# Arrival signalling for the first layer's gathers moved to per-step semaphores relayed by the sync engine, with an earlier release of the second layer's gathers

A Trainium2 kernel in raw Bass, reviewed for correctness before it was run.

## The reference

~~~python
import numpy as np
import jax
import jax.numpy as jnp
def _softmax(x, axis=-1):
    return jax.nn.softmax(x, axis=axis)
def _gelu(x):
    return jax.nn.gelu(x, approximate=True)
def _silu(x):
    return jax.nn.silu(x)
def _sigmoid(x):
    return jax.nn.sigmoid(x)
def _layernorm(x, axis=-1, eps=1e-05):
    m = jnp.mean(x, axis=axis, keepdims=True)
    v = jnp.var(x, axis=axis, keepdims=True)
    return (x - m) / jnp.sqrt(v + eps)
def _scatter_add(tgt, idx, src, axis=0):
    return tgt.at[idx].add(src)
def _segment_sum(src, seg, n):
    return jax.ops.segment_sum(src, seg, n)
kernel_name = 'mk_gnn_resnorm_d2_gnn_r8_e57a64'
def setup_inputs(seed: int=0):
    np.random.seed(seed)
    _w = jnp.asarray
    def _rec_inputs():
        import jax
        import jax.numpy as jnp
        _gk = jax.random.key(seed)
        x = -0.0005121 + 1.001 * jax.random.normal(jax.random.fold_in(_gk, 1), (12500, 64), jnp.float32)
        src = jax.random.randint(jax.random.fold_in(_gk, 2), (400000,), 0, 12500, jnp.int32)
        dst = jax.random.randint(jax.random.fold_in(_gk, 3), (400000,), 0, 12500, jnp.int32)
        _o = jnp.argsort(dst, stable=True)
        src = src[_o]
        dst = dst[_o]
        return (x, src, dst)
    x, src, dst = _rec_inputs()
    def _L0_gnn_setup():
        import jax, jax.numpy as jnp
        import numpy as np
        N_NODES = 6250
        NEG_SLOPE = 0.01
        key = jax.random.key(seed)
        ks = jax.random.split(key, 5)
        N, E, D = (N_NODES, 100000, 64)
        x = jax.random.normal(ks[0], (N, D), dtype=jnp.float32)
        edge_index = jax.random.randint(ks[1], (2, E), 0, N, dtype=jnp.int64)
        W1 = jax.random.normal(ks[2], (2 * D, D), dtype=jnp.float32) * (1.0 / np.sqrt(2 * D))
        b1 = jnp.zeros((D,), dtype=jnp.float32)
        W2 = jax.random.normal(ks[3], (D, D), dtype=jnp.float32) * (1.0 / np.sqrt(D))
        b2 = jnp.zeros((D,), dtype=jnp.float32)
        return {'x': x, 'edge_index': edge_index, 'W1': W1, 'b1': b1, 'W2': W2, 'b2': b2}
    _L0_gnn_all = _L0_gnn_setup()
    _L0_gnn_in = {k: v for k, v in _L0_gnn_all.items() if k in ('W1', 'b1', 'W2', 'b2')}
    del _L0_gnn_all
    def _L1_gnn_setup():
        import jax, jax.numpy as jnp
        import numpy as np
        DIM = 64
        HEADS = 4
        N_NODES = 6250
        N_EDGES = 100000
        NEG_SLOPE = 0.2
        key = jax.random.key(seed)
        k1, k2, k3, k4, k5 = jax.random.split(key, 5)
        meta_x = jax.random.normal(k1, (N_NODES, DIM), dtype=jnp.float32)
        meta_edge_index = jax.random.randint(k2, (2, N_EDGES), 0, N_NODES, dtype=jnp.int64)
        glorot = float(np.sqrt(2.0 / (DIM + HEADS * DIM)))
        W = jax.random.normal(k3, (DIM, HEADS * DIM), dtype=jnp.float32) * glorot
        att_src = jax.random.normal(k4, (1, HEADS, DIM), dtype=jnp.float32) * glorot
        att_dst = jax.random.normal(k5, (1, HEADS, DIM), dtype=jnp.float32) * glorot
        bias = jnp.zeros((DIM,), dtype=jnp.float32)
        return {'meta_x': meta_x, 'meta_edge_index': meta_edge_index, 'W': W, 'att_src': att_src, 'att_dst': att_dst, 'bias': bias}
    _L1_gnn_all = _L1_gnn_setup()
    _L1_gnn_in = {k: v for k, v in _L1_gnn_all.items() if k in ('W', 'att_src', 'att_dst', 'bias')}
    del _L1_gnn_all
    return {'x': x, 'src': src, 'dst': dst, 'L0_gnn_W1': _L0_gnn_in['W1'], 'L0_gnn_b1': _L0_gnn_in['b1'], 'L0_gnn_W2': _L0_gnn_in['W2'], 'L0_gnn_b2': _L0_gnn_in['b2'], 'L1_gnn_W': _L1_gnn_in['W'], 'L1_gnn_att_src': _L1_gnn_in['att_src'], 'L1_gnn_att_dst': _L1_gnn_in['att_dst'], 'L1_gnn_bias': _L1_gnn_in['bias']}
def reference(x, src, dst, L0_gnn_W1, L0_gnn_b1, L0_gnn_W2, L0_gnn_b2, L1_gnn_W, L1_gnn_att_src, L1_gnn_att_dst, L1_gnn_bias):
    import jax
    import jax.numpy as jnp
    def _L0_gnn_ref(x, edge_index, W1, b1, W2, b2):
        import jax, jax.numpy as jnp
        import numpy as np
        N_NODES = 6250
        NEG_SLOPE = 0.01
        src = edge_index[0]
        dst = edge_index[1]
        x_i = x[dst]
        x_j = x[src]
        msg_in = jnp.concatenate([x_i, x_j - x_i], axis=-1)
        h = jax.nn.leaky_relu(msg_in @ W1 + b1, NEG_SLOPE)
        h = jax.nn.leaky_relu(h @ W2 + b2, NEG_SLOPE)
        out = jax.ops.segment_sum(h, dst, num_segments=x.shape[0])
        return out
    def _L1_gnn_ref(meta_x, meta_edge_index, W, att_src, att_dst, bias):
        import jax, jax.numpy as jnp
        import numpy as np
        DIM = 64
        HEADS = 4
        N_NODES = 6250
        N_EDGES = 100000
        NEG_SLOPE = 0.2
        N = meta_x.shape[0]
        loops = jnp.arange(N, dtype=meta_edge_index.dtype)
        edge = jnp.concatenate([meta_edge_index, jnp.stack([loops, loops])], axis=1)
        src, dst = (edge[0], edge[1])
        x = (meta_x @ W).reshape(N, HEADS, DIM)
        a_src = jnp.sum(x * att_src, axis=-1)
        a_dst = jnp.sum(x * att_dst, axis=-1)
        logits = a_src[src] + a_dst[dst]
        logits = jax.nn.leaky_relu(logits, NEG_SLOPE)
        seg_max = jax.ops.segment_max(logits, dst, num_segments=N)
        ex = jnp.exp(logits - seg_max[dst])
        seg_sum = jax.ops.segment_sum(ex, dst, num_segments=N)
        alpha = ex / (seg_sum[dst] + 1e-16)
        msg = x[src] * alpha[:, :, None]
        out = jax.ops.segment_sum(msg, dst, num_segments=N)
        return out.mean(axis=1) + bias
    edge_index = jnp.stack([src, dst])
    x = _layernorm(x + _L0_gnn_ref(x, edge_index, L0_gnn_W1, L0_gnn_b1, L0_gnn_W2, L0_gnn_b2), axis=-1)
    x = _layernorm(x + _L1_gnn_ref(x, edge_index, L1_gnn_W, L1_gnn_att_src, L1_gnn_att_dst, L1_gnn_bias), axis=-1)
    return x
_drawn_inputs = setup_inputs
def setup_inputs(seed=0):
    import zlib
    import numpy as np
    out = dict(_drawn_inputs(seed))
    spreads = {'L0_gnn_b1': (0.0, 0.1), 'L0_gnn_b2': (0.0, 0.1), 'L1_gnn_bias': (0.0, 0.1)}
    factors = {'L1_gnn_att_src': 4.224, 'L1_gnn_att_dst': 8.0}
    for name, (base, spread) in spreads.items():
        noise = np.random.default_rng([zlib.crc32(name.encode()), seed]).standard_normal(out[name].shape)
        drawn = base * np.exp(spread * noise) if base else spread * noise
        out[name] = jnp.asarray(drawn.astype(out[name].dtype))
    for name, factor in factors.items():
        out[name] = (out[name] * factor).astype(out[name].dtype)
    return out
~~~

## The kernel before

This version passed the check below.

Parts that the change does not touch are left out, as marked.

~~~python
import concourse.bass as bass
from concourse import mybir
from contextlib import ExitStack
N, E, D, H = 12500, 400000, 64, 4
P = 128
NB = -(-N // P)
LAST = N - (NB - 1) * P
TG = 8
GE = TG * P
GS = 8
TS = TG * GS
NT = E // P
NG = -(-E // GE)
NS = -(-NG // GS)
G = NS * GS
T = G * TG
EP = T * P
XW = D + 1 + H
UW = H * (D + 1)
YW = UW + H + 1
BIG = 2.0 ** 100
STEPS = G + NB - 1
AHEAD = 2 * GS - 1
PAST = AHEAD + 1
BF = 3 * D
PADNODE = 1000000
NC = -(-NT // P)
RL = NT - (NC - 1) * P
NU = -(-NC // 4)
NCH = 7
BC = NB // NCH
PAIRS = NB // 2
FOURS = -(-NB // 4)
XCUT = [0, 32, 64, NB]
QCUT = [0, 32, 64, 80, NB]
EPS = 1e-5
def build(nc, x, src, dst, W1, b1, W2, b2, W, att_src, att_dst, bias, out, q_dram, x_dram, srcT_dram,
          dstT_dram, dst_dram):
    f32, i32, bf16 = mybir.dt.float32, mybir.dt.int32, mybir.dt.bfloat16
    ALU, ACT, AX = mybir.AluOpType, mybir.ActivationFunctionType, mybir.AxisListType
    ds = bass.ds
    ctx = ExitStack()
    with ctx:
        def sb(name, shape, dt=f32):
            return ctx.enter_context(nc.sbuf_tensor(name, shape, dt))
        def sem(name):
            return ctx.enter_context(nc.semaphore(name))
# ... lines 48 to 50 left out
        S = sb("S", [P, 4 * TG, P], bf16)
        ST = sb("ST", [P, TG, P], bf16)
        Y = sb("Y", [P, TG, YW])
# ... lines 54 to 99 left out
        pu = ctx.enter_context(nc.psum_tensor("pu", [P, 2 * 512], f32))
        ps = [ctx.enter_context(nc.psum_tensor(f"ps{i}", [P, 512], f32)) for i in range(6)]
# ... lines 102 to 113 left out
        h2 = Yf[:, 3 * TG * D:4 * TG * D]
        h2p = rowX[:, 0:3 * TG * D // 2].bitcast(bf16).rearrange("p (k c) -> p k c", k=3)
        h1T = rowA[:, 0:4 * P].rearrange("p (t e) -> p t e", e=P)
        Sf = S[:, 2 * TG:4 * TG, :].rearrange("p t n -> p (t n)").bitcast(f32).rearrange("p (t n) -> p t n", n=P)
        rows_i = big[:, 0:NC * P].bitcast(i32)
        rows_f = big[:, NC * P:2 * NC * P]
        srcT = big[:, 2 * NC * P:2 * NC * P + T].bitcast(i32)
        dstT = big[:, 2 * NC * P + T:2 * NC * P + 2 * T]
        ln_t = [big[:, c * BC * D:(c + 1) * BC * D].rearrange("p (b d) -> p b d", d=D) for c in range(2)]
        spare = 2 * NC * P + 2 * T
        stT = [big[0:D + 1, spare + 4 * P * k:spare + 4 * P * (k + 1)] for k in range(2)]
        res = [big[:, spare + 4 * P * k:spare + 4 * P * (k + 1)] for k in range(2, 4)]
        xT = [rowA[:, 0:BC // 2 * P], rowX[:, 0:BC // 2 * P]]
        o2 = [Yf[:, k * 512:(k + 1) * 512] for k in range(4)]
        names = "idb b2 b2in load clr wf pad cst idn b_ld bt rows_in rf rt rc q_out t_out d_out".split()
        s = {n: sem("s_" + n) for n in names}
        idx_in = [sem("idx_in0"), sem("idx_in1")]
        dst_in = [sem("dst_in0"), sem("dst_in1")]
        gath = [[sem(f"gath{l}{p}") for p in range(2)] for l in range(2)]
        row_in = sem("row_in")
        fredge_flatd = sem("fredge_flatd")
        gdone = sem("gdone")
        LAGS = [{"rel": 0, "S": 0, "stp0": 0, "stp1": 0, "sts0": 0, "sts1": 0, "z0": 0, "z1": 0, "az0": 0,
                 "az1": 0, "h0": 1, "h1": 1, "htp": 1, "hts": 1, "z2": 1, "az2": 1,
                 "h2": 2, "hi": 2, "rest": 2, "mid": 2, "lo": 3, "U": 3, "us": 4, "acc": 4},
                {"rel": 0, "S": 0, "stp": 0, "sts": 0, "ad": 0, "adx": 1, "zz": 1,
                 "lz": 1, "dw": 1, "w": 1, "sf0": 1, "sf1": 2, "y0": 2, "y1": 2, "U0": 2, "U1": 2, "nz": 3,
                 "nl": 3, "np": 3, "mnew": 3, "dd": 3, "e": 3, "mb": 3, "tm": 3, "old": 3, "acc": 4}]
        L = [{n: sem(f"l{l}_{n}") for n in LAGS[l]} for l in range(2)]
        class Turn:
            def __init__(self, eng, l, sn, r=0, b=0, tail=-1):
                self.eng, self.l, self.sn, self.r, self.b, self.tail = eng, l, sn, r, b, tail
                self.values = {}
            def has(self, lag):
                return lag > self.tail
            def after(self, stage, back):
                if back not in self.values:
                    value = self.sn + (PAST + 1 - back)
                    self.values[back] = value if isinstance(value, int) else self.eng.snap(value)
                self.eng.wait_ge(L[self.l][stage], self.values[back])
        class Past:
            def __init__(self, eng, name, n, top):
                self.eng, self.top = eng, top
                self.regs = [eng.alloc_register(f"{name}{j}") for j in range(n)]
# ... lines 158 to 161 left out
            def push(self, value):
                for a, b in zip(self.regs[::-1], self.regs[-2::-1]):
                    self.eng.reg_mov(a, b)
                self.eng.reg_mov(self.regs[0], value)
        def tails(eng, l, turn):
            for k in range(4):
                turn(Turn(eng, l, STEPS + k, tail=k))
        def prime(eng, l, names):
            for n in names.split():
                eng.sem_inc(L[l][n], PAST - LAGS[l][n])
        spl = sem("split")
        clean = sem("clean")
        dvs = sem("sg_chain")
        sgp, sgv = sem("sg_pe"), sem("sg_dve")
        centred, squared, spread, rooted, normed = [sem(f"ln_{n}") for n in "centred squared spread rooted normed".split()]
        w1_in, w1_ok = sem("w1_in"), sem("w1_ok")
        x1_ok = sem("x1_ok")
        x_in = [sem(f"x_in{k}") for k in range(3)]
        vch = sem("dve_chain")
        tab0 = {n: sem(f"tab0_{n}") for n in "tp tc m p0 r p1 v".split()}
        tab1 = {n: sem(f"tab1_{n}") for n in "tp tc m v".split()}
        fin = {n: sem(f"fin_{n}") for n in "st tp tc m v".split()}
        idle = sem("idle")
        x_out = sem("x_out")
        o_out = sem("o_out")
        block = ctx.enter_context(nc.Block())
        def supers(eng, body):
            with eng.Fori(0, NS // 2) as q:
                body(q * 2, q, 0)
                body(q * 2 + 1, q, 1)
            if NS % 2:
                body(NS - 1, NS // 2, 0)
        def apart(eng):
            eng.sem_inc(idle, 1)
        def steps(eng, l, i, first, turn):
            apart(eng)
            with eng.Fori(0, GS) as r:
                g = i * GS + r
                b0 = eng.snap(first, min_val=0, max_val=NB - 1)
                b1 = eng.value_load(Bt[0:1, ds(g + (AHEAD + 1), 1)], min_val=0, max_val=NB - 1)
                with eng.Fori(b0, b1 + 1) as b:
                    turn(Turn(eng, l, eng.snap(g + b), r, b))
                eng.reg_mov(first, b1)
        def first_block(eng, name):
            first = eng.alloc_register(name)
            eng.reg_mov(first, eng.value_load(Bt[0:1, AHEAD:AHEAD + 1], min_val=0, max_val=NB - 1))
            return first
        @block.sync
        def _(sp):
            xr = x[0:(NB - 1) * P, :].rearrange("(b p) d -> p b d", p=P)
            sp.dma_start(w1[0:D, 0:D], W1[0:D, :]).then_inc(w1_in, 16)
            sp.dma_start(w1[0:D, D:2 * D], W1[D:2 * D, :]).then_inc(w1_in, 16)
            sp.dma_start(w1[D:D + 1, 0:D], b1.rearrange("(a d) -> a d", a=1)).then_inc(w1_in, 16)
            for k in range(3):
                top = min(XCUT[k + 1], NB - 1)
                sp.dma_start(x0[:, XCUT[k]:top, :], xr[:, XCUT[k]:top, :]).then_inc(x_in[k], 16)
            sp.wait_ge(s["clr"], 1)
            sp.dma_start(x0[0:LAST, NB - 1, :], x[(NB - 1) * P:N, :]).then_inc(x_in[2], 16)
            for h in range(2):
# ... lines 221 to 227 left out
            sp.dma_start(attb[:, 1, :], att_dst.rearrange("a h d -> a (h d)").to_broadcast([P, H * D])
                         ).then_inc(s["load"], 16)
            sp.dma_start(dst_dram[0:E].rearrange("(a c) -> a c", a=16),
                         dst.rearrange("(a c) -> a c", a=16)).then_inc(s["d_out"], 16)
            sp.wait_ge(s["pad"], 1)
            sp.dma_start(dst_dram[E:EP].rearrange("(a c) -> a c", a=2),
                         rowD[0:2, 0:(EP - E) // 2]).then_inc(s["d_out"], 16)
            def q_chunk(k):
                sp.wait_ge(tab0["v"], -(-QCUT[k + 1] // 4))
                sp.dma_start(q_dram.rearrange("(b p) d -> p b d", p=P)[:, QCUT[k]:QCUT[k + 1], :],
                             pq[:, 1, QCUT[k]:QCUT[k + 1], :, :].rearrange("p b k d -> p b (k d)")
                             ).then_inc(s["q_out"], 16)
            q_chunk(0)
            q_chunk(1)
            sp.wait_ge(s["rc"], NU)
            sp.dma_start(srcT_dram[:, :], srcT).then_inc(s["t_out"], 16)
            q_chunk(2)
            sp.wait_ge(s["b2"], 1)
            sp.dma_start(b2q[:, :], b2p[0:1, :, :]).then_inc(s["b2in"], 16)
            sp.wait_ge(s["rc"], 2 * NU)
            sp.dma_start(dstT_dram[:, :], dstT).then_inc(s["t_out"], 16)
            q_chunk(3)
            sp.wait_ge(s["t_out"], 32)
            for l in range(2):
                def chunk(i, q, half):
                    sp.wait_ge(gdone, i + (l * NS + 1))
                    sp.dma_start(idx[:, half, :], srcT_dram[:, ds(i * TS, TS)]).then_inc(idx_in[half], 16)
                    sp.wait_ge(fredge_flatd, i + (l * NS + 1))
                    sp.dma_start(dstc[:, half, :], dstT_dram[:, ds(i * TS, TS)]).then_inc(dst_in[half], 16)
                    if l:
                        sp.wait_ge(sgv, i * 4 + 1)
                        for h in range(H):
                            sp.dma_start(rowD[h * GS:(h + 1) * GS, :],
                                         dst_dram[ds(i * (GS * GE), GS * GE)].rearrange("(g e) -> g e", g=GS)
                                         ).then_inc(row_in, 16)
                if l:
                    sp.wait_ge(s["d_out"], 32)
                supers(sp, chunk)
                if l == 0:
                    for c in range(NCH):
                        sp.wait_ge(x1_ok, c + 1)
                        sp.wait_ge(tab1["v"], c + 1)
                        sp.dma_start(x_dram.rearrange("(b p) d -> p b d", p=P)[:, c * BC:(c + 1) * BC, :],
                                     x1[:, c * BC:(c + 1) * BC, :]).then_inc(x_out, 16)
            sp.wait_ge(L[1]["y1"], STEPS + PAST)
            for h in range(H):
                sp.dma_start(wf[(h % 2) * D:(h % 2 + 1) * D, h // 2, :], W[:, h * D:(h + 1) * D]
                             ).then_inc(s["wf"], 16)
            for c in range(NCH):
                sp.wait_ge(normed, NCH + c + 1)
                top = min((c + 1) * BC, NB - 1)
                sp.dma_start(out[c * BC * P:top * P, :].rearrange("(b p) d -> p b d", p=P),
                             x1[:, c * BC:top, 0:D]).then_inc(o_out, 16)
            sp.dma_start(out[(NB - 1) * P:N, :], x1[0:LAST, NB - 1, 0:D]).then_inc(o_out, 16)
            sp.wait_ge(o_out, 16 * (NCH + 1))
        @block.gpsimd
        def _(pool):
            nc.gpsimd.iota(iotaf[:, :], [[1, P]], base=0, channel_multiplier=0,
                           allow_small_or_imprecise_dtypes=True).then_inc(s["cst"], 1)
            nc.gpsimd.iota(blk[:, :], [[P, NB]], base=0, channel_multiplier=0,
                           allow_small_or_imprecise_dtypes=True).then_inc(s["cst"], 1)
            nc.gpsimd.memset(ident[:, :], 0.0).then_inc(s["idn"], 1)
# ... lines 290 to 292 left out
            for l in range(2):
                if l == 0:
                    pool.wait_ge(s["q_out"], 16 * (len(QCUT) - 1))
                    pool.wait_ge(s["bt"], 2)
                    pool.wait_ge(s["t_out"], 32)
                else:
                    pool.wait_ge(x_out, 16 * NCH)
                def gathers(i, q, half):
                    n = q + 1 + (0 if l == 0 else (NS - NS // 2 if half == 0 else NS // 2))
                    pool.wait_ge(idx_in[half], n * 16)
                    def steps_before(r):
                        gone = pool.value_load(Bt[0:1, ds(i * GS + r, 1)], min_val=0, max_val=NB - 1)
                        return pool.snap(i * GS + gone + (r + PAST - AHEAD))
                    free = steps_before(0)
                    for r in range(GS):
                        pool.wait_ge(L[l]["y1" if l else "z1"], free)
                        apart(pool)
                        for t in range(r * TG, r * TG + TG):
                            o = (g1 if l else g0r)[:, half * TS + t, :]
                            nc.gpsimd.indirect_dma_start(
                                o, None, x_dram if l else q_dram,
                                bass.IndirectOffsetOnAxis(ap=idx[:, half, t:t + 1], axis=0)
                            ).then_inc(gath[l][half], 16)
                            if t % TG == TG - 1 and r < GS - 1:
                                free = steps_before(r + 1)
                supers(pool, gathers)
        @block.vector
        def _(dve):
            v = nc.vector
            count = [0]
            def link(ins):
                count[0] += 1
                ins.then_inc(vch, 1)
                dve.wait_ge(vch, count[0])
            link(v.memset(x0[:, NB - 1, :], 0.0))
            link(v.memset(onesb[:, :], 1.0))
            link(v.memset(w2d[:, :], 0.0))
            v.memset(w1[D:D + 1, D:2 * D], 0.0).then_inc(s["clr"], 1)
            v.memset(rowD[:, :], PADNODE).then_inc(s["pad"], 1)
            for k in range(2):
                link(v.memset(stT[k][D:D + 1, :], 1.0))
            link(v.memset(va2[:, :], 0.0))
            link(v.memset(S[:, :, :], 0.0))
            dve.sem_inc(sgv, 1)
            link(v.memset(srcT[:, NT:T], 0))
            link(v.memset(dstT[:, NT:T], float(PADNODE)))
# ... lines 339 to 392 left out
            def onehot(k, half, buf):
                k.after("S", 1)
                v.tensor_scalar(rel[:, :], dstc[:, half, ds(k.r * TG, TG)], blk[:, ds(k.b, 1)], None,
                                ALU.subtract).then_inc(L[k.l]["rel"], 1)
                k.after("rel", 0)
                v.tensor_tensor(S[:, ds(buf, TG), :], iotas[k.l][:, :].unsqueeze(1).to_broadcast([P, TG, P]),
                                rel[:, :].unsqueeze(2).to_broadcast([P, TG, P]),
                                ALU.is_equal).then_inc(L[k.l]["S"], 1)
            blocks = Past(dve, "block", 4, NB - 1)
            def turn0(half):
                m = L[0]
                def turn(k):
                    if k.has(4):
                        k.after("U", 4)
# ... lines 407 to 416 left out
                    if k.has(4):
                        b = blocks.back(4 - max(k.tail, 0))
                        k.after("us", 4)
                        v.tensor_tensor(x0[:, ds(b, 1), :], x0[:, ds(b, 1), :], usum[:, :].unsqueeze(1),
                                        ALU.add).then_inc(m["acc"], 1)
                    if k.has(1):
                        for h in range(2):
# ... lines 424 to 431 left out
                    if k.has(0):
                        blocks.push(k.b)
                return turn
            first0 = first_block(dve, "first0")
            def steps0(i, q, half):
                dve.wait_ge(dst_in[half], (q + 1) * 16)
                steps(dve, 0, i, first0, turn0(half))
                dve.sem_inc(fredge_flatd, 1)
            prime(dve, 0, "rel S h0 h1 h2 rest lo us acc")
            dve.sem_inc(fredge_flatd, 2)
            for n in (2, 4, 5, 6, 7):
                link(v.memset(ps[n][:, :], 0.0))
            link(v.memset(rowX[:, :], 0.0))
            dve.wait_ge(s["b2in"], 16)
            link(v.memset(Y[:, :, :], 0.0))
            dve.sem_inc(clean, 1)
            supers(dve, steps0)
            tails(dve, 0, turn0(0))
            dve.wait_ge(L[0]["acc"], STEPS + PAST)
            link(v.memset(x1[:, :, D:D + 1], 1.0))
            def chunk_of(ap, c):
                return ap[:, c * BC:(c + 1) * BC]
            def centre(y, c, base):
                mm = mean[:, c * BC:(c + 1) * BC]
                link(v.tensor_reduce(mm, y, AX.X, ALU.add))
                link(v.tensor_scalar(mm, mm, 1.0 / D, None, ALU.mult))
                v.tensor_tensor(y, y, mm.unsqueeze(2).to_broadcast([P, BC, D]), ALU.subtract).then_inc(centred, 1)
            def spreads(c, base):
                vv = var[:, c * BC:(c + 1) * BC]
                dve.wait_ge(squared, base + c + 1)
                link(v.tensor_reduce(vv, ln_t[c % 2], AX.X, ALU.add))
                v.tensor_scalar(vv, vv, 1.0 / D, EPS, ALU.mult, ALU.add).then_inc(spread, 1)
            def scale(y, c, base):
                vv = var[:, c * BC:(c + 1) * BC]
                dve.wait_ge(rooted, base + c + 1)
                link(v.reciprocal(vv, vv))
                v.tensor_tensor(y, y, vv.unsqueeze(2).to_broadcast([P, BC, D]), ALU.mult).then_inc(normed, 1)
            def logits(c):
                dve.wait_ge(tab1["m"], c + 1)
                po = ps[6 + c % 2][:, 0:BC * 2 * H].rearrange("p (b e) -> p b e", e=2 * H)
                v.tensor_copy(adst[:, c * BC:(c + 1) * BC, :], po[:, :, H:2 * H])
                v.tensor_copy(x1[:, c * BC:(c + 1) * BC, D + 1:XW], po[:, :, 0:H]).then_inc(tab1["v"], 1)
            centre(chunk_of(x0, 0), 0, 0)
            for c in range(NCH):
# ... lines 476 to 481 left out
            logits(NCH - 1)
            dve.wait_ge(tab1["v"], NCH)
            dve.wait_ge(x1_ok, NCH)
            link(v.tensor_copy(adp[:, :, 0, :], adst[:, :, :]))
            link(v.tensor_tensor(Mx[:, :, :], adst[:, :, :], adp[:, :, 0, :], ALU.subtract))
            link(v.tensor_copy(adp[:, :, 1, :], Mx[:, :, :]))
            link(v.tensor_tensor(adp[:, :, 2, :], Mx[:, :, :], adp[:, :, 1, :], ALU.subtract))
            link(v.tensor_tensor(Mx[:, :, :], x1[:, :, D + 1:XW], adst[:, :, :], ALU.add))
            link(v.scalar_tensor_tensor(Mx[:, :, :], Mx[:, :, :], 0.2, Mx[:, :, :], ALU.mult, ALU.max))
            for h in range(H):
                link(v.tensor_copy(acc[:, :, h, :], x1[:, :, 0:D + 1]))
            dve.wait_ge(x_out, 16 * NCH)
            link(v.tensor_tensor(x1[:, :, 0:D], x1[:, :, 0:D], biasb.unsqueeze(1).to_broadcast([P, NB, D]), ALU.add))
            link(v.memset(S[:, :, :], 0.0))
            link(v.tensor_copy(iotas[1][:, :], iotas[0][:, :]))
            link(v.memset(rowR[:, 0:1], -BIG))
            link(v.memset(rowR[:, GE:GE + 1], -BIG))
            link(v.memset(ps[2][:, :], 0.0))
            link(v.memset(ps[6][:, :], 0.0))
            link(v.memset(ps[7][:, :], 0.0))
            link(v.memset(Y[:, :, :], 0.0))
            link(v.memset(mnew[:, :], 0.0))
            link(v.memset(warm[:, :], 0.0))
            link(v.memset(wb[:, :, :], 0.0))
            link(v.memset(Tm[:, :, :], 0.0))
            prime(dve, 1, "rel S adx zz lz dw y0 y1 nz nl np mnew dd old acc")
            dve.sem_inc(clean, 1)
            def maxima(i, q, half):
                def lk(n, ins):
                    ins.then_inc(dvs, 1)
                    dve.wait_ge(dvs, i * 8 + n)
                dve.wait_ge(gath[1][half], q * (16 * TS) + 16 * TS)
                dve.sem_inc(gdone, 1)
                gt = g1[:, half * TS:(half + 1) * TS, D + 1:XW].rearrange("p (g j) h -> p j h g", j=TG)
                for h in range(H):
                    a = v.tensor_copy(edgeA[:, :, h * GS:(h + 1) * GS], gt[:, :, h, :])
                a.then_inc(sgv, 1)
                dve.wait_ge(row_in, i * (16 * H) + 16 * H)
                lk(1, v.tensor_tensor(rowR[:, 1:GE], rowD[:, 1:GE], rowD[:, 0:GE - 1], ALU.not_equal))
                lk(2, v.tensor_scalar(rowR[:, 1:GE], rowR[:, 1:GE], -BIG, None, ALU.mult))
                dve.wait_ge(sgp, i * 2 + 1)
                for h in range(2):
                    lk(3 + h, v.tensor_tensor_scan(rowF[:, h * 512:h * 512 + 512],
                                                   rowR[:, h * 512:h * 512 + 512], ps[3 + h][0:32, :],
                                                   -BIG if h == 0 else rowF[:, 511:512], ALU.add, ALU.max))
                rowM = rowD[:, :].bitcast(f32)
                v.tensor_tensor_scan(rowM[:, ::-1], rowR[:, 1:GE + 1][:, ::-1], rowF[:, ::-1],
                                     -BIG, ALU.add, ALU.max).then_inc(sgv, 1)
                dve.wait_ge(sgv, i * 4 + 3)
                v.tensor_scalar(rowF[0:GS, :], rowR[0:GS, 1:GE + 1], -1.0, None, ALU.is_lt).then_inc(sgv, 1)
                dve.wait_ge(sgp, i * 2 + 2)
                own = ds(half * TS, TS)
                pm = ps[3][:, 0:TG * 32].rearrange("p (j h g) -> p j h g", j=TG, h=H)
                for h in range(H):
# ... lines 536 to 553 left out
            def turn1(half):
                m = L[1]
                def turn(k):
                    t = max(k.tail, 0)
                    if k.has(2):
# ... lines 559 to 561 left out
                    if k.has(4):
                        ab = acc[:, ds(blocks1.back(4 - t), 1), :, :].rearrange("p b h d -> p (b h) d")
                        k.after("old", 4)
                        k.after("tm", 4)
                        v.tensor_tensor(ab, ab, Tm[:, :, :], ALU.add).then_inc(m["acc"], 1)
                    if k.has(1):
                        here = tiles.back(1)
                        zf = zz[:, :, :, :].rearrange("p a t h -> p (a t h)")
                        k.after("ad", 1)
                        v.tensor_reduce(adx[:, :, :],
                                        ps[2][:, 0:TG * 3 * H].rearrange("p (t k h) -> p t h k", k=3, h=H),
                                        AX.X, ALU.add).then_inc(m["adx"], 1)
                    if k.has(3):
                        b = blocks1.back(3 - t)
# ... lines 576 to 578 left out
                        v.tensor_tensor(nz[:, 0:1, :], ends[:, UW:UW + H].unsqueeze(1), adst[:, ds(b, 1), :],
                                        ALU.add).then_inc(m["nz"], 1)
                    if k.has(1):
                        k.after("adx", 1)
                        v.tensor_tensor(zz[:, 0], g1[:, ds(here, TG), D + 1:XW], adx[:, :, :], ALU.add)
                        v.tensor_tensor(zz[:, 1], edgeM[:, ds(here, TG), :], adx[:, :, :], ALU.add
                                        ).then_inc(m["zz"], 1)
                    if k.has(3):
                        k.after("nz", 3)
                        v.scalar_tensor_tensor(nz[:, 1, :], nz[:, 0, :], 0.2, nz[:, 0, :], ALU.mult, ALU.max
                                               ).then_inc(m["nl"], 1)
                    if k.has(1):
                        k.after("zz", 1)
                        v.scalar_tensor_tensor(lz[:, :, :, :].rearrange("p a t h -> p (a t h)"), zf, 0.2, zf,
                                               ALU.mult, ALU.max).then_inc(m["lz"], 1)
                    if k.has(3):
                        k.after("nl", 3)
                        v.scalar_tensor_tensor(nz[:, 2, :], ends[:, UW + H:YW].to_broadcast([P, H]), -BIG,
                                               nz[:, 1, :], ALU.add, ALU.add).then_inc(m["np"], 1)
                    if k.has(1):
                        k.after("lz", 1)
                        v.tensor_tensor(dw[:, :, :], lz[:, 0], lz[:, 1], ALU.subtract).then_inc(m["dw"], 1)
                    if k.has(3):
                        k.after("np", 3)
                        v.tensor_tensor(mnew[:, :].unsqueeze(1), nz[:, 2:3, :], mb, ALU.max
                                        ).then_inc(m["mnew"], 1)
                        k.after("mnew", 3)
                        v.tensor_tensor(dd[:, 0:1, :], mb, mnew[:, :].unsqueeze(1), ALU.subtract)
                        v.tensor_tensor(dd[:, 1, :], nz[:, 2, :], mnew[:, :], ALU.subtract).then_inc(m["dd"], 1)
                    if k.has(0):
                        k.after("sf1", 2)
# ... lines 610 to 612 left out
                    if k.has(3):
                        ab = acc[:, ds(b, 1), :, :].rearrange("p b h d -> p (b h) d")
                        k.after("e", 3)
                        v.tensor_tensor(ab, ab, ee[:, 0, :].unsqueeze(2).to_broadcast([P, H, D + 1]), ALU.mult
                                        ).then_inc(m["old"], 1)
                    if k.has(0):
                        tiles.push(k.r * TG + half * TS)
# ... lines 620 to 622 left out
            def steps1(i, q, half):
                maxima(i, q, half)
                dve.wait_ge(dst_in[half], (q + 1 + (NS - NS // 2 if half == 0 else NS // 2)) * 16)
                steps(dve, 1, i, first1, turn1(half))
                dve.sem_inc(fredge_flatd, 1)
            supers(dve, steps1)
            tails(dve, 1, turn1(0))
            dve.wait_ge(L[1]["acc"], STEPS + PAST)
            link(v.tensor_scalar(Mx[:, :, :], acc[:, :, :, D], 1e-16, None, ALU.add))
            link(v.reciprocal(Mx[:, :, :], Mx[:, :, :]))
# ... lines 633 to 646 left out
            for j in range(-2, max(ready_at) + 3):
# ... lines 648 to 651 left out
                if j in ready_at:
                    c = ready_at[j]
                    dve.wait_ge(fin["v"], (c * BC + BC - 1) // 8 + 1)
                    centre(chunk_of(x1, c)[:, :, 0:D], c, NCH)
                if j - 1 in ready_at:
# ... lines 657 to 661 left out
        def _(pe):
# ... lines 663 to 674 left out
            for k in range(FOURS + 1):
                if k < FOURS:
                    if k * 4 in XCUT:
                        pe.wait_ge(x_in[XCUT.index(k * 4)], 32 if XCUT.index(k * 4) == 2 else 16)
                    if k >= 2:
                        pe.wait_ge(tab0["tc"], k - 1)
# ... lines 681 to 699 left out
            def transposes(k, buf):
                k.after("S", 0)
                hot = S[:, ds(buf, TG), :]
                for h in range(2):
# ... lines 704 to 707 left out
                    last.then_inc(L[k.l][f"stp{h}"], 1)
            def turn0(half):
                m = L[0]
                def turn(k):
                    if k.has(3):
                        buf = ((k.sn + 1) % 4) * TG
# ... lines 714 to 731 left out
                    if k.has(0):
                        for h in range(2):
                            k.after(f"sts{h}", 0)
                            for j in range(3):
                                t_.matmul(ps[4 + h][:, 0:256], identb[:, :],
                                          g0[:, ds(k.r * TG + (half * TS + 4 * h), 4), j, :], start=(j == 0),
                                          stop=False, skip_group_check=True)
                            for t in range(4):
                                for j in range(3):
                                    last = t_.matmul(ps[4 + h][:, t * D:t * D + D], ST[:, h * 4 + t, :],
                                                     pq[:, 0, ds(k.b, 1), j, :], start=False,
                                                     stop=(t == 3 and j == 2), skip_group_check=True)
                            last.then_inc(m[f"z{h}"], 1)
                    if k.has(1):
                        k.after("h2", 2)
                        t_.matmul(ps[7][:, :], onesb[:, :], b2q[:, :], start=True, stop=False,
                                  skip_group_check=True)
                        k.after("hts", 1)
                        for j in range(4):
                            last = t_.matmul(ps[7][:, j * P:j * P + P], h1T[:, j, :], w2d[:, :], start=False,
                                             stop=(j == 3), skip_group_check=True)
                        last.then_inc(m["z2"], 1)
                return turn
            first0 = first_block(pe, "pe_first0")
            def steps0(i, q, half):
                pe.wait_ge(gath[0][half], q * (16 * TS) + 16 * TS)
                pe.sem_inc(gdone, 1)
                steps(pe, 0, i, first0, turn0(half))
            pe.wait_ge(s["b2in"], 16)
            pe.wait_ge(s["idb"], 1)
            prime(pe, 0, "stp0 stp1 htp z0 z1 U z2")
            pe.sem_inc(gdone, 2)
            pe.wait_ge(clean, 1)
            supers(pe, steps0)
            tails(pe, 0, turn0(0))
            for c in range(NCH):
                pe.wait_ge(normed, c + 1)
                for h, us in enumerate((range(0, 4), range(4, BC // 2))):
                    if c:
                        pe.wait_ge(tab1["tc"], c * 2 - 1 + h)
                    for u in us:
                        last = t_.transpose(ps[4 + h][:, u % 4 * P:u % 4 * P + P],
                                            x0[:, c * BC + u * 2:c * BC + u * 2 + 2, :]
                                            .rearrange("p b d -> p (b d)"), ident[:, :])
                    last.then_inc(tab1["tp"], 1)
                if c >= 2:
                    pe.wait_ge(tab1["v"], c - 1)
                for h, us in enumerate((range(0, 4), range(4, BC // 2))):
                    pe.wait_ge(tab1["tc"], c * 2 + 1 + h)
                    for u in us:
                        last = t_.matmul(ps[6 + c % 2][:, u * 4 * H:(u + 1) * 4 * H], xT[c % 2][:, u * P:u * P + P],
                                         va2[:, :], start=True, stop=True)
                last.then_inc(tab1["m"], 1)
            def turns(i):
                pe.wait_ge(sgv, i * 4 + 2)
                apart(pe)
                for j in range(TG):
                    last = t_.transpose(ps[3 + j // 4][0:32, (j % 4) * P:(j % 4) * P + P], edgeA[:, j, :], ident[:, :])
                last.then_inc(sgp, 1)
                rowM = rowD[:, :].bitcast(f32)
                pe.wait_ge(sgv, i * 4 + 4)
                apart(pe)
                for j in range(TG):
# ... lines 795 to 799 left out
            def sums(k, h):
# ... lines 801 to 806 left out
                last.then_inc(L[1][f"U{h}"], 1)
            def turn(k):
                if k.has(2):
                    k.after("tm", 4)
# ... lines 811 to 857 left out
        def _(act):
# ... lines 859 to 904 left out
            def to_sbuf(k):
                for h in range(2):
                    k.after(f"stp{h}", 0)
                    a_.copy(ST[:, h * 4:h * 4 + 4, :],
                            ps[h][:, 0:2 * P].bitcast(bf16).rearrange("p (t n) -> p t n", t=4)
                            ).then_inc(L[k.l][f"sts{h}"], 1)
            def turn0(k):
                m = L[0]
                if k.has(0):
# ... lines 914 to 950 left out
            for c in range(NCH):
# ... lines 952 to 954 left out
                act.wait_ge(normed, c + 1)
                a_.copy(x1[:, c * BC:(c + 1) * BC, 0:D], x0[:, c * BC:(c + 1) * BC, :]).then_inc(x1_ok, 1)
                for h, us in enumerate((range(0, 4), range(4, BC // 2))):
                    act.wait_ge(tab1["tp"], c * 2 + 1 + h)
                    if c >= 2:
                        act.wait_ge(tab1["m"], c - 1)
                    a_.copy(xT[c % 2][:, us[0] * P:(us[-1] + 1) * P], ps[4 + h][:, 0:len(us) * P]
                            ).then_inc(tab1["tc"], 1)
            act_tiles = Past(act, "act_tile", 2, 2 * TS - TG)
            act_blocks = Past(act, "act_block", 3, NB - 1)
# ... lines 965 to 970 left out
            def turn1(half):
                m = L[1]
                def turn(k):
                    if k.has(2):
                        ends(k, 1, 2)
                    if k.has(3):
                        k.after("dd", 3)
                        a_.activation(ee[:, :, :], dd[:, :, :], ACT.Exp).then_inc(m["e"], 1)
                        b = act_blocks.back(3 - max(k.tail, 0))
                        a_.copy(Mx[:, ds(b, 1), :], mnew[:, :].unsqueeze(1)).then_inc(m["mb"], 1)
                    if k.has(3):
                        k.after("e", 3)
# ... lines 983 to 992 left out
                    if k.has(1):
                        k.after("y1", 2)
                        a_.activation(wb[:, :, :], dw[:, :, :], ACT.Exp).then_inc(m["w"], 1)
                    if k.has(0):
                        act_tiles.push(k.r * TG + half * TS)
# ... lines 998 to 1004 left out
            act.wait_ge(clean, 2)
            act.wait_ge(sgv, 5)
            supers(act, steps1)
            tails(act, 1, turn1(0))
# ... lines 1009 to 1021 left out
_IN = ["x", "src", "dst", "L0_gnn_W1", "L0_gnn_b1", "L0_gnn_W2", "L0_gnn_b2", "L1_gnn_W", "L1_gnn_att_src",
       "L1_gnn_att_dst", "L1_gnn_bias"]
def kernel(**inputs):
# ... lines 1025 to 1031 left out
    for name in _IN:
        a = _np.ascontiguousarray(inputs[name])
        arrays["in_" + name] = a
        args.append(nc.dram_tensor("in_" + name, a.shape, _mybir.dt.from_np(a.dtype), kind="ExternalInput").ap())
    args.append(nc.dram_tensor("out_0", (N, D), f32, kind="ExternalOutput").ap())
    for name, shape, dt in (("q_dram", (NB * P, BF), _mybir.dt.bfloat16), ("x_dram", (NB * P, XW), f32),
                            ("srcT_dram", (P, T), i32), ("dstT_dram", (P, T), f32), ("dst_dram", (EP,), i32)):
        args.append(nc.dram_tensor(name, shape, dt, kind="Internal").ap())
# ... lines 1040 to 1043 left out
~~~

## The change

In the first layer the tensor engine used to wait for a whole super-step of 64 gathers before it began any of its 8 steps. Now every step's 8 gathers have a semaphore of their own. The sync engine collects these in order, counts them into `ready` and hands back the index buffer through `gdone`, so the tensor engine can begin each step as soon as that step's rows have landed. The second layer's gathers are also released earlier, because `y1` is primed as soon as the first layer has finished rather than after the vector engine's preparation for layer 1.

~~~diff
--- before.py
+++ after.py
@@ -128,9 +128,11 @@
         names = "idb b2 b2in load clr wf pad cst idn b_ld bt rows_in rf rt rc q_out t_out d_out".split()
         s = {n: sem("s_" + n) for n in names}
         idx_in = [sem("idx_in0"), sem("idx_in1")]
         dst_in = [sem("dst_in0"), sem("dst_in1")]
-        gath = [[sem(f"gath{l}{p}") for p in range(2)] for l in range(2)]
+        gath = [sem(f"gath{p}") for p in range(2)]
+        slot = [[sem(f"slot{p}{r}") for r in range(GS)] for p in range(2)]
+        ready = sem("ready")
         row_in = sem("row_in")
         fredge_flatd = sem("fredge_flatd")
         gdone = sem("gdone")
         LAGS = [{"rel": 0, "S": 0, "stp0": 0, "stp1": 0, "sts0": 0, "sts1": 0, "z0": 0, "z1": 0, "az0": 0,
@@ -192,14 +194,17 @@
             if NS % 2:
                 body(NS - 1, NS // 2, 0)
         def apart(eng):
             eng.sem_inc(idle, 1)
-        def steps(eng, l, i, first, turn):
+        def steps(eng, l, i, first, turn, arrive=None):
             apart(eng)
             with eng.Fori(0, GS) as r:
                 g = i * GS + r
                 b0 = eng.snap(first, min_val=0, max_val=NB - 1)
                 b1 = eng.value_load(Bt[0:1, ds(g + (AHEAD + 1), 1)], min_val=0, max_val=NB - 1)
+                if arrive is not None:
+                    arrive(g)
+                    apart(eng)
                 with eng.Fori(b0, b1 + 1) as b:
                     turn(Turn(eng, l, eng.snap(g + b), r, b))
                 eng.reg_mov(first, b1)
         def first_block(eng, name):
@@ -247,29 +252,43 @@
             sp.wait_ge(s["rc"], 2 * NU)
             sp.dma_start(dstT_dram[:, :], dstT).then_inc(s["t_out"], 16)
             q_chunk(3)
             sp.wait_ge(s["t_out"], 32)
-            for l in range(2):
-                def chunk(i, q, half):
-                    sp.wait_ge(gdone, i + (l * NS + 1))
-                    sp.dma_start(idx[:, half, :], srcT_dram[:, ds(i * TS, TS)]).then_inc(idx_in[half], 16)
-                    sp.wait_ge(fredge_flatd, i + (l * NS + 1))
-                    sp.dma_start(dstc[:, half, :], dstT_dram[:, ds(i * TS, TS)]).then_inc(dst_in[half], 16)
-                    if l:
-                        sp.wait_ge(sgv, i * 4 + 1)
-                        for h in range(H):
-                            sp.dma_start(rowD[h * GS:(h + 1) * GS, :],
-                                         dst_dram[ds(i * (GS * GE), GS * GE)].rearrange("(g e) -> g e", g=GS)
-                                         ).then_inc(row_in, 16)
-                if l:
-                    sp.wait_ge(s["d_out"], 32)
-                supers(sp, chunk)
-                if l == 0:
-                    for c in range(NCH):
-                        sp.wait_ge(x1_ok, c + 1)
-                        sp.wait_ge(tab1["v"], c + 1)
-                        sp.dma_start(x_dram.rearrange("(b p) d -> p b d", p=P)[:, c * BC:(c + 1) * BC, :],
-                                     x1[:, c * BC:(c + 1) * BC, :]).then_inc(x_out, 16)
+            def chunk(l, i, half):
+                sp.wait_ge(gdone, i + (l * NS + 1))
+                sp.dma_start(idx[:, half, :], srcT_dram[:, ds(i * TS, TS)]).then_inc(idx_in[half], 16)
+                sp.wait_ge(fredge_flatd, i + (l * NS + 1))
+                sp.dma_start(dstc[:, half, :], dstT_dram[:, ds(i * TS, TS)]).then_inc(dst_in[half], 16)
+            def landed(q, half):
+                apart(sp)
+                for r in range(GS):
+                    sp.wait_ge(slot[half][r], q * (16 * TG) + 16 * TG)
+                    sp.sem_inc(ready, 1)
+                sp.sem_inc(gdone, 1)
+            for i in range(2):
+                chunk(0, i, i)
+            with sp.Fori(0, (NS - 2) // 2) as q:
+                for half in range(2):
+                    landed(q, half)
+                    chunk(0, q * 2 + (half + 2), half)
+            for i in range((NS - 2) // 2 * 2, NS):
+                landed(i // 2, i % 2)
+                if i + 2 < NS:
+                    chunk(0, i + 2, i % 2)
+            for c in range(NCH):
+                sp.wait_ge(x1_ok, c + 1)
+                sp.wait_ge(tab1["v"], c + 1)
+                sp.dma_start(x_dram.rearrange("(b p) d -> p b d", p=P)[:, c * BC:(c + 1) * BC, :],
+                             x1[:, c * BC:(c + 1) * BC, :]).then_inc(x_out, 16)
+            def chunk1(i, q, half):
+                chunk(1, i, half)
+                sp.wait_ge(sgv, i * 4 + 1)
+                for h in range(H):
+                    sp.dma_start(rowD[h * GS:(h + 1) * GS, :],
+                                 dst_dram[ds(i * (GS * GE), GS * GE)].rearrange("(g e) -> g e", g=GS)
+                                 ).then_inc(row_in, 16)
+            sp.wait_ge(s["d_out"], 32)
+            supers(sp, chunk1)
             sp.wait_ge(L[1]["y1"], STEPS + PAST)
             for h in range(H):
                 sp.dma_start(wf[(h % 2) * D:(h % 2 + 1) * D, h // 2, :], W[:, h * D:(h + 1) * D]
                              ).then_inc(s["wf"], 16)
@@ -311,9 +330,9 @@
                             o = (g1 if l else g0r)[:, half * TS + t, :]
                             nc.gpsimd.indirect_dma_start(
                                 o, None, x_dram if l else q_dram,
                                 bass.IndirectOffsetOnAxis(ap=idx[:, half, t:t + 1], axis=0)
-                            ).then_inc(gath[l][half], 16)
+                            ).then_inc(gath[half] if l else slot[half][r], 16)
                             if t % TG == TG - 1 and r < GS - 1:
                                 free = steps_before(r + 1)
                 supers(pool, gathers)
         @block.vector
@@ -447,8 +466,9 @@
             dve.sem_inc(clean, 1)
             supers(dve, steps0)
             tails(dve, 0, turn0(0))
             dve.wait_ge(L[0]["acc"], STEPS + PAST)
+            prime(dve, 1, "y1")
             link(v.memset(x1[:, :, D:D + 1], 1.0))
             def chunk_of(ap, c):
                 return ap[:, c * BC:(c + 1) * BC]
             def centre(y, c, base):
@@ -503,15 +523,15 @@
             link(v.memset(mnew[:, :], 0.0))
             link(v.memset(warm[:, :], 0.0))
             link(v.memset(wb[:, :, :], 0.0))
             link(v.memset(Tm[:, :, :], 0.0))
-            prime(dve, 1, "rel S adx zz lz dw y0 y1 nz nl np mnew dd old acc")
+            prime(dve, 1, "rel S adx zz lz dw y0 nz nl np mnew dd old acc")
             dve.sem_inc(clean, 1)
             def maxima(i, q, half):
                 def lk(n, ins):
                     ins.then_inc(dvs, 1)
                     dve.wait_ge(dvs, i * 8 + n)
-                dve.wait_ge(gath[1][half], q * (16 * TS) + 16 * TS)
+                dve.wait_ge(gath[half], q * (16 * TS) + 16 * TS)
                 dve.sem_inc(gdone, 1)
                 gt = g1[:, half * TS:(half + 1) * TS, D + 1:XW].rearrange("p (g j) h -> p j h g", j=TG)
                 for h in range(H):
                     a = v.tensor_copy(edgeA[:, :, h * GS:(h + 1) * GS], gt[:, :, h, :])
@@ -753,11 +773,9 @@
                         last.then_inc(m["z2"], 1)
                 return turn
             first0 = first_block(pe, "pe_first0")
             def steps0(i, q, half):
-                pe.wait_ge(gath[0][half], q * (16 * TS) + 16 * TS)
-                pe.sem_inc(gdone, 1)
-                steps(pe, 0, i, first0, turn0(half))
+                steps(pe, 0, i, first0, turn0(half), lambda g: pe.wait_ge(ready, g + 1))
             pe.wait_ge(s["b2in"], 16)
             pe.wait_ge(s["idb"], 1)
             prime(pe, 0, "stp0 stp1 htp z0 z1 U z2")
             pe.sem_inc(gdone, 2)
~~~

## The check

The check is the build for the chip, then a run in the instruction-level simulator with its race detector on. The run must end, and the outputs must be finite and agree with the reference within bounds. The ways it can end:

A. it passes
B. a data race: two accesses to the same memory (SBUF, PSUM or DRAM) that nothing orders, a PSUM bank conflict among them
C. a semaphore race: a wait that different increments can meet, or an increment or clear that is not ordered with a wait and can change what the wait sees
D. deadlock or hang: instructions wait on each other for ever, whether the build finds the cycle, the simulator stops, or the run times out
E. NaN or inf turns up in an output or on the way
F. wrong values: finite, but they differ from the reference by more than the check allows
G. a read of memory that was never written or still holds another tile's data, or an access out of bounds
H. the build refuses the kernel: no space, an operand or instruction that the hardware rules do not allow, or a check of the builder such as low-precision accumulation
I. the chip stops the program with an error

## The review, before the run

Constants: NB=98, NS=49, GS=8, TG=8, TS=64, G=392, STEPS=489, PAST=16.

**Gather data, g0 (RAW).** The eight gathers of a step each add 16 to `slot[half][r]`. SP waits for `q * (16 * TG) + 16 * TG`, which is 128 per use, so the wait passes only when all eight have landed. That is the full-count rule of the Trainium skill's "DMA: Bandwidth & Descriptors". The next use of the same semaphore cannot add early: it needs `idx_in[half]`, whose load SP issues only after `landed` for that half. SP then does `sp.sem_inc(ready, 1)` and PE waits `ready >= g + 1`. `ready` has one incrementer, in step order, and reaches 392. Safe.

**g0 reuse (WAR).** This is unchanged. Pool waits on `z1` for `g + Bt[g] + 1`, the last turn of step g-16. The prime of 16 covers the first 16 steps.

**idx reuse.** SP waits for all eight slots of a super before it reloads that half of `idx`. The order is now direct instead of passing through PE.

**SP loop coverage.** (NS-2)//2 = 23 trips land supers 0..45 and load 2..47. The remainder `range(46, 49)` lands 46, 47 and 48 with q = 23, 23, 24, and loads 48. The largest slice in the loop ends at 47*64+64 = 3072, and super 48 ends at 3136 = T. Safe.

**gdone.** PE primes 2 and SP adds 49, giving 51 as before. Chunk i waits for i+1. For i=2 that is 3, which is the prime plus SP's own first increment. Layer 1 waits for 50, 51, 52 and so on; DVE supplies 52 onward. No wait can be met by the wrong party.

**Deadlock.** SP is now serial: `landed(i-1)`, `chunk(i+1)`, `landed(i)`. `chunk(i+1)` waits `fredge_flatd >= i+2`, which means DVE has finished super i-1. PE cannot enter super i before that.

This hangs only if DVE's last turn s of super i-1 needs PE's turn s+1. `after(stage, back)` needs turn sn + lag - back of the producer. Every visible use has back >= lag: `U` 4 against 3, `h2` 2/2, `hts` 1/1, `S` 1/0. DVE therefore needs PE only up to turn s, for which `ready` = 8i is already signalled. The cost is a small bubble at each super boundary, not a cycle.

**Start and tail.** `chunk(0,0)` and `chunk(0,1)` run on the primes, and `landed(0,0)` needs only gathers that are already free to go. After super 48, SP moves on to the `x1_ok` and `tab1["v"]` waits as before. The tail turns skip stage z, so they need no `ready`.

**Layer 1 `gath[half]`.** It is now used only by layer 1 and starts at zero. The wait is `q * (16 * TS) + 16 * TS`, with 64 gathers per super. Safe.

**Early `y1` prime.** This place deserves the least trust. The total prime stays 14, since `y1` left the later list. Pool may now write g1 while DVE still builds `adp`, `Mx` and `acc`, adds `biasb`, copies `iotas`, and clears buffers.

Pool still waits `x_out, 16 * NCH`. That follows `x1_ok` and `tab1["v"]` for all seven chunks, hence every read of g0, x0 and `ln_t` made by layer 0 and the first norm. Most of what DVE touches afterwards is live in layer 1 and cannot share bytes with g1. The exceptions are sources that may be dead afterwards, `biasb` and `iotas[0]`, whose allocation is not shown. Both must survive g0, so they are outside g1 if g1 shares g0's space.

**Builder.** About 130 semaphores are visible, 15 more than before, against the 256 on the core, of which some are reserved. `apart(eng)` after `arrive(g)` puts an instruction between that wait and the block loop, as elsewhere in the kernel. The wait expressions use loop variables only.

**PSUM, numerics, shapes.** No operand, bank or arithmetic changes, and the values match the version that passed.

Chances: A 77%, B 8%, C 3%, D 6%, E 1%, F 1%, G 1%, H 3%, I 0%.

Forecast: A

## The result

The version passed the check. It also gave the right result on a Trainium2 chip.

## Which parts matter

Each of these was run through the same check:

- the change without its part at lines 251 to 271 (from `for l in range(2):`) of the kernel before: deadlocked ("DeadlockException: Deadlock detected! / simulate(): machine quiescent with 8 timeline(s) still parked — deadlock: /   core 0 I-2646: parked on SemWait { wait: SyncWait { sync_type: semaphore, id: 161, ant_name: Some("l0_hi"), wait_mode: sem_ge_reg, wait_value: None, wait_reg: Some("DVE_tmp_2641") }, receive_overhead_ns: 7 }")

## Why

The check passed, so every wait was met and the race detector saw no unordered pair in that run. The lines below explain why.

**Step data.** A step's eight gathers add 8 × 16 = 128 to their own `slot[half][r]`. SP waits for `q * (16 * TG) + 16 * TG`, which is 128(q+1). The threshold is the sum of everything issued on that semaphore so far, so no gather of the step can still be in flight. The same semaphore gets no increment from a later super in the meantime, because that half's `idx` is reloaded only after `landed`. One semaphore per half with a threshold per step would have been the slip. Increments from gathers of step r+1 could then fill the count of step r, the hazard the Trainium skill's "DMA: Bandwidth & Descriptors" describes for DMAs that share a semaphore.

**Relay.** SP is the only engine that increments `ready`, in step order, 49 × 8 = 392 times. PE waits `ready >= g + 1`, at most 392, before the block loop that reads `g0`.

**Index reuse and `gdone`.** In layer 0, PE's prime of 2 and SP's 49 increments give 51, the total PE alone gave before. Chunk i waits for i+1. Chunk 2 therefore needs `landed(0, 0)`, which stands before it in SP's stream.

**SP's serial order.** SP runs `landed(0)`, `chunk(2)`, `landed(1)`, `chunk(3)` and so on. `chunk(2)` waits `fredge_flatd >= 3`: the prime of 2 plus DVE's end of super 0. `landed(1)`, which lets PE into step 8, comes after that wait.

So DVE must be able to end super 0 with PE no further than step 7. A wait at turn sn with `back` needs the producer's turn sn + lag - back. For DVE's `U` that is sn + 3 - 4, one turn behind. A DVE turn wait with back smaller than lag on a stage that PE signals would have closed a cycle at the first super boundary.

**Coverage.** 23 loop trips land supers 0 to 45 and load 2 to 47. The tail lands 46 to 48 and loads 48. A bound one trip short, with no remainder, would have starved PE.

**Early `y1`.** The prime is still 14 (16 - 2) and is still given once. Pool also waits `x_out, 16 * NCH` before any layer-1 gather. SP issues each of those stores after `x1_ok` and `tab1["v"]` for that chunk. ACT's layer-1 turns still stand behind `act.wait_ge(clean, 2)`. Keeping `y1` in the later list as well would have primed it twice and let Pool run 14 turns too far.

**The run with the old SP loop.** In code order, PE's `ready` wait stands before its first block loop, and the only increment of `ready` stands in `landed`, which that run lacks. `gdone` also stays at 2, since PE's own per-super increment is gone. PE thus waits for an increment that no engine makes. The run deadlocked, and the message names a wait on `l0_hi` whose register is `DVE_tmp_2641`. That fits DVE starving behind PE through stages whose lines are left out; the other parked timelines are not printed.

**Not settled.** That run shows that the SP part is needed, not that each line in it is. Neither the early `y1` prime nor the `apart` calls were run without. The allocation of `g0` and `g1` is left out, so freedom from overlap with `biasb` or `iotas[0]` rests on the pass.

## On a chip

This version also gave the right result on a Trainium2 chip, so little is open for these inputs. Per the skill's DMA page, the SDMA engines that serve a transfer finish independently, so arrival order can differ from run to run. The full-count waits in the code cover that; other timings and inputs were not run.

## The review in hindsight

The forecast was right. The deciding step was the deadlock analysis: it wrote out SP's serial order, saw that the `fredge_flatd` wait stands before the next `landed`, and reduced the question to whether DVE's last turn of a super needs PE's next turn, using the formula sn + lag - back. The run with the old SP loop agrees that `landed` is what lets PE proceed.

There is one real flaw in the support. The list "`U` 4 against 3, `h2` 2/2, `hts` 1/1, `S` 1/0" is offered for what DVE needs, but the printed `h2` and `hts` waits stand in PE's `turn0`. DVE's visible layer-0 turn waits are `S`, `rel`, `U` and `us`, and more are in lines left out; the deadlock message points to one of them, on `l0_hi`. The conclusion held, but it rested on fewer DVE waits than the list suggests.

Naming the early `y1` prime as the least trusted place was reasonable, since its buffers' allocation is not printed.

## What to carry to other kernels

When one engine takes over signalling for another, write its new serial order and check each wait in it: what satisfies it must not depend on a signal that stands later in the same stream. Give each group of DMAs that is consumed separately and may be in flight beside another its own semaphore, and wait for the full sum issued on it. Count primes plus increments before and after the move; in the run with the old SP loop, which deadlocked, the new counter had no source at all.
